# A change to a kernel

A Trainium2 kernel in raw Bass. Each change is traced through the code before it is run; then its result is given, and at the end why.

## The inputs

From the reference program:

~~~python
kernel_name = 'mk_flamingo_gated_d2_seqx_r8_9332f6'
~~~

The reference program's inputs, by name, type and shape:

~~~text
x: float32 [16, 128, 128]
ctx_512: float32 [16, 77, 64]
g_xattn: float32 [2]
g_ffn: float32 [2]
L0_xattn_Wq: float32 [128, 128]
L0_xattn_Wkv: float32 [256, 64]
L0_xattn_Wo: float32 [128, 128]
L0_ffn_gate_w: float32 [128, 8]
L0_ffn_w1: float32 [8, 128, 512]
L0_ffn_w2: float32 [8, 512, 128]
L1_xattn_Wq: float32 [128, 128]
L1_xattn_bq: float32 [128]
L1_xattn_Wk: float32 [64, 128]
L1_xattn_bk: float32 [128]
L1_xattn_Wv: float32 [64, 128]
L1_xattn_bv: float32 [128]
L1_xattn_Wo: float32 [128, 128]
L1_xattn_bo: float32 [128]
L1_ffn_Wr: float32 [8, 128]
L1_ffn_br: float32 [8]
L1_ffn_W1: float32 [8, 512, 128]
L1_ffn_b1: float32 [8, 512]
L1_ffn_W2: float32 [8, 128, 512]
L1_ffn_b2: float32 [8, 128]
L1_ffn_gamma: float32 [128]
L1_ffn_beta: float32 [128]
~~~

## The kernel

This version passes the check below. Parts that the changes do not touch are left out, as marked.

~~~python
from contextlib import ExitStack
import concourse.bass as bass
from concourse import mybir
F32 = mybir.dt.float32
I32 = mybir.dt.int32
U32 = mybir.dt.uint32
BF16 = mybir.dt.bfloat16
ALU = mybir.AluOpType
ACT = mybir.ActivationFunctionType
AX = mybir.AxisListType
P = 128
B = 16
D = 128
T = 128
KL = 77
C = 64
H = 16
HD = D // H
E = 8
F = 512
FC = F // P
EPS = 1e-5
SCALE = HD ** -0.5
NTOK = B * T
NPAIR = 2 * NTOK
REGION = P + NTOK
ROW = D + 2
NT = 39
UN = 4
VW = 18
VB = H * VW
VPAD = 32 - VW
G = 4
DEEP = 9
L_GROUPS = ((0, 2), (2, 6), (6, 10), (10, 14), (14, 16))
class Step:
    def __init__(self, c, i=None):
        self.c, self.i = c, i
    def back(self, n):
        return Step(self.c - n, self.i)
    def at(self, mult, add=0):
        v = self.c * mult + add
        return v if self.i is None else self.i * (UN * mult) + v
    def lap(self, n, mult, add=0):
        v = (self.c // n) * mult + add
        return v if self.i is None else self.i * (UN // n * mult) + v
    def slot(self, n):
        return self.c % n
class Stage:
    def __init__(self, sem, n, every=1, base=0):
        self.sem, self.n, self.every, self.base = sem, n, every, base
    def wait(self, eng, b, k=None):
        v = b.lap(self.every, self.n, self.base + (self.n if k is None else k))
        if not isinstance(v, int) or v > self.base:
            eng.wait_ge(self.sem, v)
class Ring:
    def __init__(self, sems, per, n=0):
        self.sems, self.per = sems, per
        self.done = [per * len(range(r, n, UN)) for r in range(UN)]
    def __getitem__(self, r):
        return self.sems[r]
    def wait(self, eng, b):
        r = b.slot(UN)
        v = b.lap(UN, self.per, self.per + self.done[r])
        if not isinstance(v, int) or v > self.done[r]:
            eng.wait_ge(self.sems[r], v)
def pipeline(eng, n, lead, deep, step):
    trips = (n - lead) // UN
    for s in range(lead):
        step(Step(s))
    with eng.Fori(0, trips) as i:
        for u in range(UN):
            step(Step(lead + u, i))
    for s in range(lead + trips * UN, n + deep):
        step(Step(s))
def build(nc, a, out):
    ctx = ExitStack()
    with ctx:
        def sb(name, shape, dt=F32):
            return ctx.enter_context(nc.sbuf_tensor(name, shape, dt))
        def sem(name):
            return ctx.enter_context(nc.semaphore(name))
# ... lines 83 to 95 left out
        def part(user, p, n, dt=F32):
            words = n if dt == F32 else n // 2
            o = taken[user]
            taken[user] += words
            assert o + words <= 5300
            ap = room[0:p, o:o + words]
            return ap if dt == F32 else ap.bitcast(dt)
# ... lines 103 to 162 left out
        ob = [sb(f"ob{r}", [P, 2, D]) for r in range(UN)]
        obx = wb1[:, :].rearrange("p (k b d) -> p k b d", k=2, b=B)
        mix = wa1[:, 0:B * D].rearrange("p (b d) -> p b d", b=B)
        nrm = wa1[:, B * D:2 * B * D].rearrange("p (b d) -> p b d", b=B)
        res = wa2[:, 0:B * D].rearrange("p (b d) -> p b d", b=B)
        lst = sb("lst", [P, 2, 6])
        lmv = sb("lmv", [P, B, 2])
        lrs = sb("lrs", [P, 4, B])
        ident = sb("ident", [P, P])
        identb = sb("identb", [P, P], BF16)
# ... lines 173 to 212 left out
        bank = [ctx.enter_context(nc.psum_tensor(f"bank{i}", [P, 512], F32)) for i in range(8)]
        xg_dram = nc.dram_tensor("xg_rows", [E * REGION, ROW], F32, kind="Internal").ap()
        o_dram = [nc.dram_tensor(f"o_rows{l}", [NPAIR + NT * P, D], F32, kind="Internal").ap() for l in range(2)]
        ld = {k: sem("ld_" + k) for k in
              ("x0", "x1", "x2", "x3", "ctx", "w0", "g0", "w1", "wa1", "wa2", "wb1", "wb2", "bias")}
        phase = sem("phase")
        const = sem("const")
        own = {e: sem("own_" + e) for e in ("pool", "dve", "act", "pe")}
        told = {k: sem("m_" + k) for k in
                ("ident", "rows", "vz", "consts", "tg", "ctxT", "ctxS", "wT", "w", "perm", "woT", "woS", "late") + tuple(
                    f"{k}{l}" for l in range(2) for k in ("k", "v", "kzd", "kza", "vd", "va", "count", "tiles"))}
        def tell(eng, name):
            eng.sem_inc(told[name], 1)
        def hear(eng, name):
            eng.wait_ge(told[name], 1)
        counts = {e: 0 for e in own}
        def linker(eng, name):
            def link(ins):
                counts[name] += 1
                ins.then_inc(own[name], 1)
                eng.wait_ge(own[name], counts[name])
            return link
        ONE = dict(cmb=2, ln1=2, rs1=3, xn=1, t1=1, c1=1, q=1, qe=1, sc=4, mx=4, mp=2, mt=1, mtc=1, st=4, ex=4,
                   pv=4, od=1, ot=1, rc=2, nt=1, ns=1, wo=1, x2=1,
                   xt=1, xtc=1, id=3, wc=1, m1=1, act=FC, m2=1, oc=1)
        PAIR = dict(f1=4, rs2=2, f2=2, t2=1, c2=1, lg=1, f3=9, ew=1, rk=1, f4=9)
        both = {k: sem(f"s_{k}") for k in ONE | PAIR}
        per_tile = ("xt", "xtc", "id", "wc", "m1", "act", "m2", "oc")
        layers = [
            {k: Stage(both[k], n, 1, l * n * (NT if k in per_tile else 0 if k == "cmb" else B)) for k, n in ONE.items()}
            | {k: Stage(both[k], n, 2, l * n * (B // 2)) for k, n in PAIR.items()}
            for l in range(2)]
        l_row = [sem(f"l_row{g}") for g in range(4)]
        l_sum, l_mv, l_rs = sem("l_sum"), sem("l_mv"), sem("l_rs")
        l_nrm, l_gam, l_res = sem("l_nrm"), sem("l_gam"), sem("l_res")
        l_store, l_bet = sem("l_store"), sem("l_bet")
        def rings(name, per, n):
            sems = [sem(f"{name}{r}") for r in range(UN)]
            return [Ring(sems, per, l * n) for l in range(2)]
        s_xg = rings("s_xg", 16, NT)
        s_os = rings("s_os", 16, NT)
        s_ob = rings("s_ob", 32, B)[0]
        s_sc = [sem(f"s_sc{r}") for r in range(2)]
        SC_LAYER = 64 * B // 4
        block = ctx.enter_context(nc.Block())
        def end_phase(eng):
            eng.drain().then_inc(phase, 1)
        def apart(eng):
            eng.nop(nofuse=True)
        def seq(b):
            return slice(b.c * D, (b.c + 1) * D)
        def live(b):
            return 0 <= b.c < B
        def steps(step):
            for s in range(B + DEEP):
                step(Step(s))
        def by_group(ap, o):
            return ap[:, :].rearrange("p (g r) -> p g r", g=G)[:, :, o:o + G]
        def live_pair(b):
            return b.c % 2 == 1 and live(b)
        def row(v):
            return v.rearrange("(o d) -> o d", o=1)
        LATE = [
# ... lines 276 to 286 left out
        def tile_live(t):
            return t.i is not None or 0 <= t.c < NT
        @block.sync
        def _(sp):
            def load(dst, src, key):
                sp.dma_start(dst, src).then_inc(ld[key], 16)
            load(ctx_nat[:, :, :], a["ctx_512"].rearrange("b k c -> k b c"), "ctx")
            load(wkv_nat[:, :, :], a["L0_xattn_Wkv"].rearrange("(s o) c -> o s c", s=2), "w0")
# ... lines 295 to 303 left out
            def load_rest():
                load(wa1[:, :].rearrange("p (e f) -> p e f", e=E), a["L0_ffn_w1"].rearrange("e d f -> d e f"), "wa1")
                load(wa2[:, :].rearrange("p (e c d) -> p e c d", e=E, c=FC),
                     a["L0_ffn_w2"].rearrange("e (c p) d -> p e c d", p=P), "wa2")
                with nc.allow_non_contiguous_dma(reason="two biases of 128 numbers, reordered"):
                    for dst, src in LATE:
                        load(dst, src, "w1")
                load(wb1[:, :].rearrange("p (e c d) -> p e c d", e=E, c=FC),
                     a["L1_ffn_W1"].rearrange("e (c p) d -> p e c d", p=P), "wb1")
                load(wb2[:, :].rearrange("p (e f) -> p e f", e=E), a["L1_ffn_W2"].rearrange("e d f -> d e f"), "wb2")
            def attention():
                S = layers[1]
                for c in range(B):
                    s = Step(c)
                    S["cmb"].wait(sp, s.back(UN))
                    for k in range(2):
                        sp.dma_start(ob[s.slot(UN)][:, k, :], o_dram[0][k * NTOK + c * T:k * NTOK + (c + 1) * T, :])\
                            .then_inc(s_ob[s.slot(UN)], 16)
            def load_tiles(l):
                S = layers[l]
                hear(sp, f"tiles{l}")
                for r in range(2):
                    sp.wait_ge(s_sc[r], 64 + SC_LAYER * (l + 1))
                row = sp.alloc_register(f"row{l}")
                def tile(t):
                    S["xt"].wait(sp, t.back(UN))
                    apart(sp)
                    S["id"].wait(sp, t.back(UN))
                    apart(sp)
                    sp.reg_load(row, r_row[0:1, bass.ds(t.at(1), 1)])
                    r = sp.snap(row, min_val=0, max_val=E * REGION - P)
                    sp.dma_start(xg[t.slot(UN)][:, :], xg_dram[bass.ds(r, P), :]).then_inc(s_xg[l][t.slot(UN)], 16)
                pipeline(sp, NT, UN, 0, tile)
            load_rest()
            load_tiles(0)
            sp.wait_ge(phase, 8)
            attention()
            hear(sp, "late")
            layers[1]["ex"].wait(sp, Step(B - 1))
            load(b2_rows.rearrange("p (e f) -> p e f", e=E)[:, :, 0:D], a["L1_ffn_b2"].partition_broadcast(P), "bias")
            load_tiles(1)
            sp.wait_ge(phase, 16)
            def pair_rows(k, g):
                return o_dram[1][k * NTOK + 4 * g * T:k * NTOK + 4 * (g + 1) * T, :].rearrange("(b p) d -> p b d", b=4)
            for g in range(4):
                for k in range(2):
                    sp.dma_start(obx[:, k, 4 * g:4 * (g + 1), :], pair_rows(k, g)).then_inc(l_row[g], 16)
            for b in range(0, B, 2):
                sp.wait_ge(l_res, b + 2)
                sp.dma_start(out[b:b + 2].rearrange("b p d -> p b d"), res[:, b:b + 2, :]).then_inc(l_store, 16)
            sp.wait_ge(l_store, 16 * B // 2)
        @block.gpsimd
        def _(pool):
            link = linker(pool, "pool")
            def fill(out_, pattern, base, mult, keep=ALU.not_equal, value=1.0):
                link(pool.affine_select(out=out_, in_=out_, compare_op=keep, fill=value, base=base,
                                        pattern=pattern, channel_multiplier=mult))
            def iota(out_, pattern, base, mult):
                pool.iota(out_, pattern=pattern, base=base, channel_multiplier=mult,
                          allow_small_or_imprecise_dtypes=True).then_inc(own["pool"], 1)
                counts["pool"] += 1
            link(pool.memset(ident[:, :], 0.0))
            fill(ident[:, :], [[-1, P]], 0, 1)
            tell(pool, "ident")
            link(pool.memset(rows[:, :, :], 1.0))
            fill(rows[:, :, :], [[-HD, G], [-32, G]], 0, 1, ALU.is_ge, 0.0)
            fill(rows[:, :, :], [[HD, G], [32, G]], HD - 1, -1, ALU.is_ge, 0.0)
            link(pool.memset(zero_row[:, :], 0.0))
            link(pool.memset(ctxT[C:C + 1, :], 1.0))
            tell(pool, "rows")
            link(pool.memset(v_x[:, :], 0.0))
            for g in range(G):
                link(pool.memset(v_h[:, :, 4 * g:4 * g + 4, 16 + g % 2:17 + g % 2], 1.0))
            tell(pool, "vz")
            link(pool.memset(mhalf[:, :], -0.5))
# ... lines 379 to 382 left out
            one = of_head[:, 6 * G:7 * G]
            link(pool.tensor_tensor(four, pair[:, :, 0, :], pair[:, :, 1, :], ALU.add))
            link(pool.tensor_tensor(two, four[:, 0:2, :], four[:, 2:4, :], ALU.add))
            link(pool.tensor_tensor(one, two[:, 0, :], two[:, 1, :], ALU.add))
            link(pool.tensor_scalar(less[:, :, :], one.unsqueeze(2).to_broadcast([P, G, KL]), -1.0, None, ALU.mult))
            for r in range(2):
                link(pool.memset(mxp[r][:, :], 0.0))
# ... lines 390 to 408 left out
            def rsqrt(stage_, b, out_, tmp, var, exp_):
                apart(pool)
                pool.tensor_scalar(tmp, var, EPS, None, ALU.add).then_inc(stage_.sem, 1)
                stage_.wait(pool, b, 1)
                pool.tensor_tensor(out_, tmp, exp_, ALU.pow).then_inc(stage_.sem, 1)
            def attention(l):
                S = layers[l]
                def scatter(b, j, ks=(0, 1)):
                    at = b.c - 1 + j
                    for k in ks:
                        pool.indirect_dma_start(
                            out=xg_dram, in_=xfa[:, at, :], in_offset=None,
                            out_offset=bass.IndirectOffsetOnAxis(ap=slots[:, at, k:k + 1], axis=0),
                        ).then_inc(s_sc[b.c // 2 % 2], 16)
                def step(s):
# ... lines 424 to 439 left out
                    if live(b2):
                        r = b2.slot(2)
                        hi = by_group(mxp[r], 0)
                        lo = by_group(mxp[r], G)
                        m = mx[r][:, :].rearrange("p (i j) -> p i j", i=G)
                        S["mx"].wait(pool, b2)
                        S["mt"].wait(pool, b2.back(2))
                        pool.tensor_copy(hi, m).then_inc(S["mp"].sem, 1)
                        S["mp"].wait(pool, b2, 1)
                        pool.tensor_tensor(lo, m, hi, ALU.subtract).then_inc(S["mp"].sem, 1)
                    if live_pair(b8):
                        S["f4"].wait(pool, b8, 4)
                        S["f2"].wait(pool, b8)
                        scatter(b8, 0, (0,))
                        if b8.c == B - 1:
                            scatter(b8, 0, (1,))
                            scatter(b8, 1)
                    if live_pair(b9) and b9.c < B - 1:
                        scatter(b9, 0, (1,))
                        scatter(b9, 1)
                return step
            def scatter_tiles(l):
                S = layers[l]
                def tile(t):
                    S["oc"].wait(pool, t)
                    S["id"].wait(pool, t)
                    apart(pool)
                    pool.indirect_dma_start(
                        out=o_dram[l], in_=o_sb[t.slot(UN)][:, :], in_offset=None,
                        out_offset=bass.IndirectOffsetOnAxis(ap=ids[t.slot(UN)][:, :], axis=0),
                    ).then_inc(s_os[l][t.slot(UN)], 16)
                pipeline(pool, NT, UN, 0, tile)
                for r in range(UN):
                    pool.wait_ge(s_os[l][r], s_os[l].done[r] + 16 * len(range(r, NT, UN)))
            for l in range(2):
                steps(attention(l))
                end_phase(pool)
                pool.wait_ge(phase, 4 + 8 * l)
                scatter_tiles(l)
                end_phase(pool)
                pool.wait_ge(phase, 8 + 8 * l)
            def finish(b):
                pool.wait_ge(l_nrm, b + 1)
                pool.tensor_tensor(nrm[:, b, :], nrm[:, b, :], gam[:, :], ALU.mult).then_inc(l_gam, 1)
                pool.wait_ge(l_gam, b + 1)
                pool.tensor_tensor(res[:, b, :], nrm[:, b, :], x[:, b * D:(b + 1) * D], ALU.add).then_inc(l_res, 1)
            pool.wait_ge(l_bet, 1)
            for n, (lo, hi) in enumerate(L_GROUPS):
                eps_, r_, q_, nq = (lrs[:, k, lo:hi] for k in range(4))
                pool.wait_ge(l_mv, hi)
                pool.tensor_scalar(eps_, lmv[:, lo:hi, 1], EPS, None, ALU.add).then_inc(l_rs, 1)
                pool.wait_ge(l_rs, 4 * n + 1)
                pool.tensor_tensor(r_, eps_, mhalf[:, 0:hi - lo], ALU.pow).then_inc(l_rs, 1)
                pool.wait_ge(l_rs, 4 * n + 2)
                pool.tensor_tensor(q_, lmv[:, lo:hi, 0], r_, ALU.mult).then_inc(l_rs, 1)
                pool.wait_ge(l_rs, 4 * n + 3)
                pool.tensor_scalar(nq, q_, -1.0, None, ALU.mult).then_inc(l_rs, 1)
                for b in range(*(L_GROUPS[n - 1] if n else (0, 0))):
                    finish(b)
            for b in range(*L_GROUPS[-1]):
                finish(b)
        @block.tensor
        def _(pe):
            link = linker(pe, "pe")
            def mm(out_, lhsT, rhs, start=True, stop=True):
                return pe.matmul(out_, lhsT, rhs, start=start, stop=stop)
            def tr(out_, in_, n, idn=ident):
                return pe.transpose(out_, in_, idn[0:n, 0:n])
            def set_up(l):
                if l == 0:
                    hear(pe, "ident")
                    pe.wait_ge(ld["w0"], 16 * 3)
                    tr(bank[0][:, 0:P], w_nat[:, 0, :], P)
                    tr(bank[0][0:C, P:2 * P], wkv_nat[:, 0, :], P)
                    link(tr(bank[0][0:C, 2 * P:3 * P], wkv_nat[:, 1, :], P))
                    tell(pe, "wT")
                    pe.wait_ge(ld["ctx"], 16)
                    for b in range(B):
                        ins = tr(bank[2 + b // 6][0:C, b % 6 * KL:(b % 6 + 1) * KL], ctx_nat[:, b, :], KL)
                    link(ins)
                    tell(pe, "ctxT")
                    hear(pe, "w")
                    hear(pe, "rows")
                    hear(pe, "ctxS")
                    k0, v_banks = 5, (2, 3, 4, 0)
                else:
                    pe.wait_ge(ld["w1"], 16 * len(LATE))
                    S = layers[0]
                    S["x2"].wait(pe, Step(B - 1))
# ... lines 529 to 532 left out
                for g in range(3):
                    n = min(6, B - 6 * g) * KL
                    ins = mm(bank[k0 + g][:, 0:n], wk[l][:, :], ctxT[:, 6 * g * KL:6 * g * KL + n])
                link(ins)
# ... lines 537 to 545 left out
            def attention(l):
                S = layers[l]
                def scores_for_max(b, gs):
                    S["qe"].wait(pe, b)
                    if b.c == 0 and 0 in gs:
                        hear(pe, f"kzd{l}")
                        hear(pe, f"kza{l}")
                    for g in gs:
                        S["ex"].wait(pe, b.back(1), g + 1)
                        rows32 = slice(32 * g, 32 * g + 32)
                        mm(bank[g][:, 0:G * KL], q_s[b.slot(2)][rows32, :],
                           kz[rows32, :, b.c * KL:(b.c + 1) * KL]).then_inc(S["sc"].sem, 1)
                def keep_clock(n):
                    for _ in range(n):
                        mm(bank[5][:, 2 * T:4 * T], identb[:, :], wide[:, :])
                def scores(b, js):
                    for j in js:
                        for g in range(G):
                            if j == 0:
                                S["mx"].wait(pe, b, g + 1)
                            rows32 = slice(32 * g, 32 * g + 32)
                            mm(bank[g][0:KL, j * T:(j + 1) * T], kz[rows32, j, b.c * KL:(b.c + 1) * KL],
                               q_s[b.slot(2)][rows32, :], j == 0, False)
                def less_max(b):
                    S["mtc"].wait(pe, b)
                    for j in range(G):
                        for g in range(G):
                            rows32 = slice(32 * g, 32 * g + 32)
                            ins = mm(bank[g][0:KL, j * T:(j + 1) * T], less[rows32, j, :], mxs[rows32, :],
                                     False, j == G - 1)
                            if j == G - 1:
                                ins.then_inc(S["st"].sem, 1)
# ... lines 578 to 590 left out
                def step(s):
# ... lines 592 to 605 left out
                    if live(b3):
                        S["mp"].wait(pe, b3)
                        S["qe"].wait(pe, Step(min(b3.c + 1, B - 1)))
                        tr(bank[4][:, 2 * P:2 * P + T // 2].bitcast(BF16), mxp[b3.slot(2)][:, :], P, identb)\
                            .then_inc(S["mt"].sem, 1)
# ... lines 611 to 624 left out
                    if live(b5):
                        S["ns"].wait(pe, b5)
                        ins = mm(bank[6][:, 3 * P:4 * P], ons[:, :], wo[l][:, :], True, l == 0)
                        if l == 1:
                            ins = mm(bank[6][:, 3 * P:4 * P], one_row[:, :], bo_row[:, :], False, True)
                        ins.then_inc(S["wo"].sem, 1)
                    if live(b1):
# ... lines 632 to 644 left out
                    if live_pair(b7):
                        S["f3"].wait(pe, b7, 8)
                        r0, r1 = bank[7][:, 272:280], bank[7][:, 280:288]
                        mm(r0, tri[:, :], mb[:, 0, :], True, False)
                        mm(r0, onesb[:, :], cum[:, :], False, True)
                        mm(r1, tri[:, :], mb[:, 1, :], True, False)
                        mm(r1, onesb[:, :], mb[:, 0, :], False, False)
                        mm(r1, onesb[:, :], cum[:, :], False, True).then_inc(S["rk"].sem, 1)
                return step
            def experts(l):
                S = layers[l]
                e_reg = [pe.alloc_register(f"expert{l}_{k}") for k in range(UN)]
                def load_expert(t):
                    apart(pe)
                    pe.reg_load(e_reg[t.slot(UN)], r_exp[0:1, bass.ds(t.at(1), 1)])
                def expert_of(t):
                    return pe.snap(e_reg[t.slot(UN)], min_val=0, max_val=(E - 1) * F)
                def step(s):
                    t1, t2 = s.back(1), s.back(2)
                    if tile_live(s):
                        s_xg[l].wait(pe, s)
                        S["xtc"].wait(pe, s.back(1))
                        tr(bank[0][:, 0:P], xg[s.slot(UN)][:, 0:D], P).then_inc(S["xt"].sem, 1)
                        load_expert(s)
                    if tile_live(t1):
                        S["xtc"].wait(pe, t1)
                        S["act"].wait(pe, t1.back(2))
                        bk = bank[1 + t1.slot(2)]
                        S["wc"].wait(pe, t1)
                        for c in range(FC):
                            ins = mm(bk[:, c * P:(c + 1) * P], w1s[t1.slot(2)][:, c * P:(c + 1) * P],
                                     xgT[t1.slot(2)][:, :])
                        ins.then_inc(S["m1"].sem, 1)
                    if tile_live(t2):
                        S["oc"].wait(pe, t2.back(2))
                        bk, e2 = bank[5 + t2.slot(2)], expert_of(t2)
                        for c in range(FC):
                            S["act"].wait(pe, t2, c + 1)
                            ins = mm(bk[:, 0:D], hidT[t2.slot(2)][:, c * P:(c + 1) * P],
                                     wa2[:, bass.ds(e2 + c * D, D)], c == 0, c == FC - 1)
                        ins.then_inc(S["m2"].sem, 1)
                return step
            set_up(0)
            hear(pe, "woS")
            hear(pe, "consts")
            pe.wait_ge(ld["g0"], 16 * 3)
            for l in range(2):
                S = layers[l]
                steps(attention(l))
                S["f4"].wait(pe, Step(B - 1), 6)
                link(mm(bank[7][:, 0:E], onesb[:, :], cum[:, :]))
                tell(pe, f"count{l}")
                if l == 0:
                    set_up(1)
                    pe.wait_ge(ld["wa1"], 16)
                    pe.wait_ge(ld["wa2"], 16)
                else:
                    pe.wait_ge(ld["wb1"], 16)
                    pe.wait_ge(ld["wb2"], 16)
                    for g in range(2 * E):
                        src = (wb1 if g < E else wb2)[:, g % E * F:(g % E + 1) * F]
                        if g >= 4:
                            pe.wait_ge(w_copied, g - 3)
                        for c in range(FC):
                            ins = tr(bank[g % 4][:, c * P:(c + 1) * P], src[:, c * P:(c + 1) * P], P)
                        ins.then_inc(w_turned, 1)
                end_phase(pe)
                pe.wait_ge(phase, 4 + 8 * l)
                pipeline(pe, NT, 8, 2, experts(l))
                end_phase(pe)
                pe.wait_ge(phase, 8 + 8 * l)
        @block.scalar
        def _(act):
            link = linker(act, "act")
            def copy(out_, in_):
                return act.activation(out_, in_, ACT.Copy)
            def heads(l, c, g, src):
                return copy(v_h[:, 4 * c:4 * c + 4, G * g:G * g + G, HD * (g % 2):HD * (g % 2) + HD],
                            src.rearrange("p (b g j d) -> p g b j d", b=4, g=G, j=G)[:, g])
            def set_up(l):
                if l == 0:
                    hear(act, "ctxT")
                    for g in range(3):
                        n = min(6, B - 6 * g) * KL
                        link(copy(ctxT[0:C, 6 * g * KL:6 * g * KL + n], bank[2 + g][0:C, 0:n]))
                    tell(act, "ctxS")
                    hear(act, "perm")
                    act.wait_ge(ld["g0"], 16 * 3)
                    link(act.activation(tg[:, :], g_in[:, :], ACT.Tanh))
                    tell(act, "tg")
                    chunks, k0, v_banks = (1,), 5, (2, 3, 4, 0)
                else:
                    chunks, k0, v_banks = (0, 1, 2), 0, (3, 4, 5, 6)
                hear(act, f"k{l}")
                for g in chunks:
                    n = min(6, B - 6 * g) * KL
                    for j in range(G):
                        link(act.activation(kz[:, j, 6 * g * KL:6 * g * KL + n], bank[k0 + g][:, 0:n], ACT.Identity,
# ... lines 743 to 759 left out
            def attention(l):
                S = layers[l]
                def exps(b, g):
                    S["st"].wait(act, b, g + 1)
                    S["pv"].wait(act, b.back(2), g + 1)
                    act.activation(probs[b.slot(2)][g][:, :], bank[g][0:KL, :], ACT.Exp).then_inc(S["ex"].sem, 1)
# ... lines 766 to 813 left out
            def experts(l):
                S = layers[l]
                func = ACT.Gelu_apprx_tanh if l == 0 else ACT.Relu
                c_reg = [act.alloc_register(f"column{l}_{k}") for k in range(UN)]
                def step(s):
                    if tile_live(s):
                        S["xt"].wait(act, s)
                        S["m1"].wait(act, s.back(2))
                        copy(xgT[s.slot(2)][:, :], bank[0][:, 0:P]).then_inc(S["xtc"].sem, 1)
                    t = s.back(1)
                    if tile_live(t):
                        S["m1"].wait(act, t)
                        S["m2"].wait(act, t.back(2))
                        bk, hid = bank[1 + t.slot(2)], hidT[t.slot(2)]
                        if l == 0:
                            act.activation(hid[:, :], bk[:, :], func).then_inc(S["act"].sem, FC)
                        else:
                            act.reg_load(c_reg[t.slot(UN)], r_col[0:1, bass.ds(t.at(1), 1)])
                            e4 = act.snap(c_reg[t.slot(UN)], min_val=0, max_val=(E - 1) * FC)
                            for c in range(FC):
                                act.activation(hid[:, c * P:(c + 1) * P], bk[:, c * P:(c + 1) * P], func,
                                               bias=b1_cols[:, bass.ds(e4 + c, 1)]).then_inc(S["act"].sem, 1)
                return step
            set_up(0)
            hear(act, "consts")
            for l in range(2):
                if l == 1:
                    hear(act, "late")
                steps(attention(l))
                if l == 0:
                    set_up(1)
                else:
                    for g in range(2 * E):
                        act.wait_ge(w_turned, g + 1)
                        dst = (wa1 if g < E else wa2)[:, g % E * F:(g % E + 1) * F]
                        copy(dst, bank[g % 4][:, :]).then_inc(w_copied, 1)
                end_phase(act)
                act.wait_ge(phase, 4 + 8 * l)
                pipeline(act, NT, 8, 1, experts(l))
                end_phase(act)
                act.wait_ge(phase, 8 + 8 * l)
            for n, (lo, hi) in enumerate(L_GROUPS):
                act.wait_ge(l_rs, 4 * n + 4)
                for b in range(lo, hi):
                    act.activation(nrm[:, b, :], mix[:, b, :], ACT.Identity, scale=lrs[:, 1, b:b + 1],
                                   bias=lrs[:, 3, b:b + 1]).then_inc(l_nrm, 1)
        @block.vector
        def _(_dve):
            dve = nc.vector
            link = linker(dve, "dve")
            def bc3(ap, n):
                return ap.unsqueeze(1).to_broadcast([P, n, ap.shape[1]])
            def inner(ap, n):
                return ap.unsqueeze(2).to_broadcast([P, ap.shape[1], n])
            def order_heads(dst, src):
                for k in range(2):
                    link(dve.tensor_copy(dst.rearrange("p (k i c d) -> p k c i d", k=2, i=4, c=2)[:, k],
                                         src.rearrange("p (k c i d) -> p k c i d", k=2, i=4, c=2)[:, k]))
            def heads(c, g, src):
                return dve.tensor_copy(v_h[:, 4 * c:4 * c + 4, G * g:G * g + G, HD * (g % 2):HD * (g % 2) + HD],
                                       src.rearrange("p (b g j d) -> p g b j d", b=4, g=G, j=G)[:, g])
            def set_up(l):
                if l == 0:
                    link(dve.memset(wk[0][C:C + 1, :], 0.0))
                    link(dve.memset(wv[0][C:C + 1, :], 0.0))
                    hear(dve, "wT")
                    link(dve.tensor_copy(wk[0][0:C, :], bank[0][0:C, P:2 * P]))
                    link(dve.tensor_copy(wq[0][:, :], bank[0][:, 0:P]))
                    link(dve.tensor_copy(wv[0][0:C, :], bank[0][0:C, 2 * P:3 * P]))
# ... lines 883 to 889 left out
                    for g in (0, 2):
                        n = min(6, B - 6 * g) * KL
                        for j in range(G):
                            link(dve.tensor_scalar(kz[:, j, 6 * g * KL:6 * g * KL + n], bank[5 + g][:, 0:n],
                                                   mask[:, j:j + 1], None, ALU.mult))
                    tell(dve, "kzd0")
                    v_banks = (2, 3, 4, 0)
# ... lines 897 to 905 left out
            def late():
                link(dve.tensor_scalar(bqs[:, :], bq[:, :], SCALE, None, ALU.mult))
                link(dve.tensor_scalar(gam[:, :], gam[:, :], tg[:, 3:4], None, ALU.mult))
                link(dve.tensor_scalar(bet[:, :], bet[:, :], tg[:, 3:4], None, ALU.mult))
                tell(dve, "late")
            def norm_stats(stage_, b, src, st_, mv_, k0):
                apart(dve)
                dve.bn_stats(st_, src).then_inc(stage_.sem, 1)
                stage_.wait(dve, b, k0 + 1)
                apart(dve)
                dve.bn_aggr(mv_, st_).then_inc(stage_.sem, 1)
            def attention(l):
                S = layers[l]
                def step(s):
                    b2, b5, b7, b8 = (s.back(n) for n in (2, 5, 7, 8))
                    if live(s):
                        if l == 1:
                            cm = S["cmb"]
                            s_ob.wait(dve, s)
                            for k in range(2):
                                if k:
                                    cm.wait(dve, s, 1)
                                dve.scalar_tensor_tensor(x[:, seq(s)], ob[s.slot(UN)][:, k, :],
                                                         w01g[:, 2 * s.c + k:2 * s.c + k + 1], x[:, seq(s)],
                                                         ALU.mult, ALU.add).then_inc(cm.sem, 1)
                            cm.wait(dve, s, 2)
                        elif s.c % 4 == 0:
# ... lines 933 to 945 left out
                    if live_pair(b8):
                        f4, c = S["f4"], b8.c
                        S["rk"].wait(dve, b8)
                        dve.tensor_tensor(rk[:, :, :], bank[7][:, 272:288].rearrange("p (j e) -> p j e", j=2),
                                          bc3(regoff[:, :], 2), ALU.add).then_inc(f4.sem, 1)
                        f4.wait(dve, b8, 1)
                        dve.tensor_tensor(pick[:, :, :].rearrange("p (j k) e -> p k j e", k=2),
# ... lines 953 to 956 left out
                        with nc.allow_low_precision(reason="row numbers, exact in float32 and int32"):
                            dve.tensor_reduce(slots[:, c - 1:c + 1, :].rearrange("p j k -> p (j k)"), pick[:, :, :],
                                              AX.X, ALU.add).then_inc(f4.sem, 1)
                        dve.tensor_copy(xfa[:, c - 1:c + 1, D + 1], ei[:, :, 0]).then_inc(f4.sem, 1)
                        dve.tensor_tensor(cum[:, :], cum[:, :], mb[:, 0, :], ALU.add).then_inc(f4.sem, 1)
                        f4.wait(dve, b8, 5)
                        dve.tensor_tensor(cum[:, :], cum[:, :], mb[:, 1, :], ALU.add).then_inc(f4.sem, 1)
                        S["ew"].wait(dve, b8)
                        dve.tensor_scalar(gden[:, :], gexp[:, :], 1.0, None, ALU.add).then_inc(f4.sem, 1)
                        f4.wait(dve, b8, 7)
                        wv_ = w01[:, 2 * (c - 1):2 * (c + 1)].rearrange("p (j k) -> p j k", j=2)
# ... lines 968 to 970 left out
                    if live_pair(b7):
# ... lines 972 to 977 left out
                        else:
                            dve.tensor_tensor(lg[:, :, :], raw, bc3(br[:, :], 2), ALU.add).then_inc(f3.sem, 1)
                        f3.wait(dve, b7, 1)
                        for j in range(2):
# ... lines 982 to 992 left out
                        ohv = oh[:, :, :].rearrange("p (j k) e -> p j k e", k=2)
                        dve.tensor_tensor(mb[:, :, :], ohv[:, :, 0, :], ohv[:, :, 1, :], ALU.add).then_inc(f3.sem, 1)
                        dve.tensor_tensor(gap[:, :], top[:, :, 1], top[:, :, 0], ALU.subtract).then_inc(f3.sem, 1)
                    def maxima(gs):
                        r = b2.slot(2)
                        S["mp"].wait(dve, b2.back(2))
                        for g in gs:
                            S["sc"].wait(dve, b2, g + 1)
                            dve.tensor_reduce(mx[r][:, G * g:G * g + G],
                                              bank[g][:, 0:G * KL].rearrange("p (j k) -> p j k", j=G),
                                              AX.X, ALU.max).then_inc(S["mx"].sem, 1)
                    if live(b2):
                        maxima((0, 1))
                    if live(b5):
                        S["wo"].wait(dve, b5)
                        dve.scalar_tensor_tensor(x[:, seq(b5)], bank[6][:, 3 * P:4 * P], tg[:, l:l + 1], x[:, seq(b5)],
                                                 ALU.mult, ALU.add).then_inc(S["x2"].sem, 1)
                    if live(b2):
                        maxima((2, 3))
# ... lines 1012 to 1021 left out
            def route(l):
                tt, ts = dve.tensor_tensor, dve.tensor_scalar
                def total(out_, in_):
                    link(dve.tensor_reduce(out_, in_, AX.X, ALU.add))
                hear(dve, f"count{l}")
                link(dve.tensor_copy(nE[:, :], bank[7][:, 0:E]))
# ... lines 1028 to 1039 left out
                link(tt(t_j[:, :], iotat[:, :], t_f[:, :], ALU.subtract))
                link(ts(t_j[:, :], t_j[:, :], float(P), None, ALU.mult))
                link(ts(t_n[:, :], t_n[:, :], float(-P), None, ALU.add))
                link(tt(t_rel[:, :], t_j[:, :], t_n[:, :], ALU.min))
                link(ts(t_ec[:, :], t_e[:, :], float(E - 1), None, ALU.min))
                link(dve.scalar_tensor_tensor(t_row[:, :], t_ec[:, :], float(REGION), t_rel[:, :], ALU.mult, ALU.add))
                link(ts(r_row[:, :], t_row[:, :], float(P), None, ALU.add))
                link(ts(r_exp[:, :], t_ec[:, :], float(F), None, ALU.mult))
                link(dve.scalar_tensor_tensor(t_valid[:, :], t_rel[:, :], iotap[:, :], t_j[:, :], ALU.add, ALU.is_ge))
                link(tt(t_alt[:, :], t_valid[:, :], altbase[:, :], ALU.mult))
                link(tt(t_alt[:, :], altbase[:, :], t_alt[:, :], ALU.subtract))
                tell(dve, f"tiles{l}")
                if l == 1:
                    link(ts(r_col[:, :], t_ec[:, :], float(FC), None, ALU.mult))
            def experts(l):
                S = layers[l]
                w_reg = [dve.alloc_register(f"w_expert{l}_{k}") for k in range(UN)]
                def step(s):
                    if tile_live(s):
                        dve.reg_load(w_reg[s.slot(UN)], r_exp[0:1, bass.ds(s.at(1), 1)])
                        e = dve.snap(w_reg[s.slot(UN)], min_val=0, max_val=(E - 1) * F)
                        S["m1"].wait(dve, s.back(2))
                        apart(dve)
                        dve.tensor_copy(w1s[s.slot(2)][:, :], wa1[:, bass.ds(e, F)]).then_inc(S["wc"].sem, 1)
                    t = s.back(1)
                    if tile_live(t):
                        r, idt = t.slot(UN), S["id"]
                        s_xg[l].wait(dve, t)
                        b = t.back(UN)
                        s_os[l].wait(dve, b)
                        one = bass.ds(t.at(1), 1)
                        dve.tensor_scalar(idf[:, 0:1], xg[r][:, D + 1:D + 2], t_e[:, one], float(NTOK),
                                          ALU.not_equal, ALU.mult).then_inc(idt.sem, 1)
                        idt.wait(dve, t, 1)
                        dve.tensor_tensor(idf[:, 1:2], idf[:, 0:1], xg[r][:, D:D + 1], ALU.add).then_inc(idt.sem, 1)
                        idt.wait(dve, t, 2)
                        dve.tensor_scalar(ids[r][:, :], idf[:, 1:2], t_valid[:, one], t_alt[:, one],
                                          ALU.mult, ALU.add).then_inc(idt.sem, 1)
                    t = s.back(2)
                    if tile_live(t):
                        S["m2"].wait(dve, t)
                        b = t.back(UN)
                        s_os[l].wait(dve, b)
                        o, src = o_sb[t.slot(UN)][:, :], bank[5 + t.slot(2)][:, 0:D]
                        if l == 0:
                            ins = dve.tensor_copy(o, src)
                        else:
                            e = dve.snap(w_reg[t.slot(UN)], min_val=0, max_val=(E - 1) * F)
                            ins = dve.tensor_tensor(o, src, b2_rows[:, bass.ds(e, D)], ALU.add)
                        ins.then_inc(S["oc"].sem, 1)
                return step
            set_up(0)
            hear(dve, "consts")
            hear(dve, "tg")
            for l in range(2):
                link(dve.memset(cum[:, :], 0.0))
                if l == 1:
                    link(dve.tensor_scalar(w01g[:, :], w01[:, :], tg[:, 2:3], None, ALU.mult))
                steps(attention(l))
                S = layers[l]
                S["f4"].wait(dve, Step(B - 1))
                S["x2"].wait(dve, Step(B - 1))
                route(l)
                if l == 0:
                    set_up(1)
                end_phase(dve)
                dve.wait_ge(phase, 4 + 8 * l)
                if l == 1:
                    dve.wait_ge(ld["bias"], 16)
                pipeline(dve, NT, 8, 2, experts(l))
                end_phase(dve)
                if l == 0:
                    dve.wait_ge(ld["w1"], 16 * len(LATE))
                    late()
                else:
                    xv = x[:, :].rearrange("p (b d) -> p b d", b=B)
                    link(dve.tensor_tensor(xv, xv, bet[:, :].unsqueeze(1).to_broadcast([P, B, D]), ALU.add))
                    dve.sem_inc(l_bet, 1)
                dve.wait_ge(phase, 8 + 8 * l)
            for b in range(B + 1):
                if b < B:
                    dve.wait_ge(l_row[b // 4], 32)
                    dve.scalar_tensor_tensor(mix[:, b, :], obx[:, 0, b, :], w01[:, 2 * b:2 * b + 1],
                                             xfa[:, b, 0:D], ALU.mult, ALU.add).then_inc(l_sum, 1)
                if b >= 1:
                    dve.wait_ge(l_sum, 3 * b)
                    dve.bn_aggr(lmv[:, b - 1, :], lst[:, (b - 1) % 2, :]).then_inc(l_mv, 1)
                if b < B:
                    dve.wait_ge(l_sum, 3 * b + 1)
                    dve.scalar_tensor_tensor(mix[:, b, :], obx[:, 1, b, :], w01[:, 2 * b + 1:2 * b + 2],
                                             mix[:, b, :], ALU.mult, ALU.add).then_inc(l_sum, 1)
                    dve.wait_ge(l_sum, 3 * b + 2)
                    dve.bn_stats(lst[:, b % 2, :], mix[:, b, :]).then_inc(l_sum, 1)
NAMES = ["x", "ctx_512", "g_xattn", "g_ffn", "L0_xattn_Wq", "L0_xattn_Wkv", "L0_xattn_Wo", "L0_ffn_gate_w", "L0_ffn_w1",
         "L0_ffn_w2", "L1_xattn_Wq", "L1_xattn_bq", "L1_xattn_Wk", "L1_xattn_bk", "L1_xattn_Wv", "L1_xattn_bv",
         "L1_xattn_Wo", "L1_xattn_bo", "L1_ffn_Wr", "L1_ffn_br", "L1_ffn_W1", "L1_ffn_b1", "L1_ffn_W2", "L1_ffn_b2",
         "L1_ffn_gamma", "L1_ffn_beta"]
def kernel(**inputs):
    import numpy as _np
    import concourse.bacc as _bacc
    from concourse import mybir as _mybir
    from concourse.bass_utils import run_bass_kernel_spmd as _run
    nc = _bacc.Bacc("TRN2", target_bir_lowering=False, num_devices=1)
    arrays, args = {}, {}
    for name in NAMES:
        v = _np.ascontiguousarray(inputs[name])
        arrays[f"in_{name}"] = v
        args[name] = nc.dram_tensor(f"in_{name}", v.shape, _mybir.dt.from_np(v.dtype), kind="ExternalInput").ap()
    out = nc.dram_tensor("out_0", (B, T, D), _mybir.dt.float32, kind="ExternalOutput").ap()
    build(nc, args, out)
    r = _run(nc, [arrays], core_ids=[0])
    return r.results[0]["out_0"]
~~~

## The check

Each version is built for the chip and then run in the instruction-level simulator with its race detector on. The run must end, and the outputs must be finite and agree with the reference within bounds. A version can fail by a data race, a semaphore race, a deadlock, NaN or inf, wrong values, a read of memory that it has not written, or a refusal by the build. The simulator fills memory that was never written with NaN and refuses most reads of bytes that still belong to an earlier tile.

## Change 1, to the kernel above

~~~diff
--- before.py
+++ after.py
@@ -33,6 +33,8 @@
 G = 4
 DEEP = 9
 L_GROUPS = ((0, 2), (2, 6), (6, 10), (10, 14), (14, 16))
+L_LOADS = ((0, 2), (2, 4), (4, 8), (8, 12), (12, 16))
+L_ADDS = (2, 5, 7, 10, 13, 14, 15)
 class Step:
     def __init__(self, c, i=None):
         self.c, self.i = c, i
@@ -242,8 +244,9 @@
             {k: Stage(both[k], n, 1, l * n * (NT if k in per_tile else 0 if k == "cmb" else B)) for k, n in ONE.items()}
             | {k: Stage(both[k], n, 2, l * n * (B // 2)) for k, n in PAIR.items()}
             for l in range(2)]
-        l_row = [sem(f"l_row{g}") for g in range(4)]
+        l_row = [sem(f"l_row{g}") for g in range(len(L_LOADS))]
         l_sum, l_mv, l_rs = sem("l_sum"), sem("l_mv"), sem("l_rs")
+        l_nq, l_add = sem("l_nq"), sem("l_add")
         l_nrm, l_gam, l_res = sem("l_nrm"), sem("l_gam"), sem("l_res")
         l_store, l_bet = sem("l_store"), sem("l_bet")
         def rings(name, per, n):
@@ -342,14 +345,19 @@
             layers[1]["ex"].wait(sp, Step(B - 1))
             load(b2_rows.rearrange("p (e f) -> p e f", e=E)[:, :, 0:D], a["L1_ffn_b2"].partition_broadcast(P), "bias")
             load_tiles(1)
-            sp.wait_ge(phase, 16)
-            def pair_rows(k, g):
-                return o_dram[1][k * NTOK + 4 * g * T:k * NTOK + 4 * (g + 1) * T, :].rearrange("(b p) d -> p b d", b=4)
-            for g in range(4):
+            for r in range(UN):
+                sp.wait_ge(s_os[1][r], s_os[1].done[r] + 16 * len(range(r, NT, UN)))
+            def pair_rows(k, lo, hi):
+                return o_dram[1][k * NTOK + lo * T:k * NTOK + hi * T, :].rearrange("(b p) d -> p b d", p=P)
+            for g, (lo, hi) in enumerate(L_LOADS):
                 for k in range(2):
-                    sp.dma_start(obx[:, k, 4 * g:4 * (g + 1), :], pair_rows(k, g)).then_inc(l_row[g], 16)
+                    sp.dma_start(obx[:, k, lo:hi, :], pair_rows(k, lo, hi)).then_inc(l_row[g], 16)
             for b in range(0, B, 2):
-                sp.wait_ge(l_res, b + 2)
+                by_dve = len([c for c in L_ADDS if c < b + 2])
+                if b + 2 > by_dve:
+                    sp.wait_ge(l_res, b + 2 - by_dve)
+                if by_dve:
+                    sp.wait_ge(l_add, by_dve)
                 sp.dma_start(out[b:b + 2].rearrange("b p d -> p b d"), res[:, b:b + 2, :]).then_inc(l_store, 16)
             sp.wait_ge(l_store, 16 * B // 2)
         @block.gpsimd
@@ -476,24 +484,22 @@
                 end_phase(pool)
                 pool.wait_ge(phase, 4 + 8 * l)
                 scatter_tiles(l)
-                end_phase(pool)
-                pool.wait_ge(phase, 8 + 8 * l)
+                if l == 0:
+                    end_phase(pool)
+                    pool.wait_ge(phase, 8)
             def finish(b):
                 pool.wait_ge(l_nrm, b + 1)
                 pool.tensor_tensor(nrm[:, b, :], nrm[:, b, :], gam[:, :], ALU.mult).then_inc(l_gam, 1)
-                pool.wait_ge(l_gam, b + 1)
-                pool.tensor_tensor(res[:, b, :], nrm[:, b, :], x[:, b * D:(b + 1) * D], ALU.add).then_inc(l_res, 1)
+                if b not in L_ADDS:
+                    pool.wait_ge(l_gam, b + 1)
+                    pool.tensor_tensor(res[:, b, :], nrm[:, b, :], x[:, b * D:(b + 1) * D], ALU.add).then_inc(l_res, 1)
             pool.wait_ge(l_bet, 1)
             for n, (lo, hi) in enumerate(L_GROUPS):
-                eps_, r_, q_, nq = (lrs[:, k, lo:hi] for k in range(4))
+                eps_, r_ = (lrs[:, k, lo:hi] for k in range(2))
                 pool.wait_ge(l_mv, hi)
                 pool.tensor_scalar(eps_, lmv[:, lo:hi, 1], EPS, None, ALU.add).then_inc(l_rs, 1)
-                pool.wait_ge(l_rs, 4 * n + 1)
+                pool.wait_ge(l_rs, 2 * n + 1)
                 pool.tensor_tensor(r_, eps_, mhalf[:, 0:hi - lo], ALU.pow).then_inc(l_rs, 1)
-                pool.wait_ge(l_rs, 4 * n + 2)
-                pool.tensor_tensor(q_, lmv[:, lo:hi, 0], r_, ALU.mult).then_inc(l_rs, 1)
-                pool.wait_ge(l_rs, 4 * n + 3)
-                pool.tensor_scalar(nq, q_, -1.0, None, ALU.mult).then_inc(l_rs, 1)
                 for b in range(*(L_GROUPS[n - 1] if n else (0, 0))):
                     finish(b)
             for b in range(*L_GROUPS[-1]):
@@ -711,8 +717,9 @@
                 end_phase(pe)
                 pe.wait_ge(phase, 4 + 8 * l)
                 pipeline(pe, NT, 8, 2, experts(l))
-                end_phase(pe)
-                pe.wait_ge(phase, 8 + 8 * l)
+                if l == 0:
+                    end_phase(pe)
+                    pe.wait_ge(phase, 8)
         @block.scalar
         def _(act):
             link = linker(act, "act")
@@ -850,10 +857,11 @@
                 end_phase(act)
                 act.wait_ge(phase, 4 + 8 * l)
                 pipeline(act, NT, 8, 1, experts(l))
-                end_phase(act)
-                act.wait_ge(phase, 8 + 8 * l)
+                if l == 0:
+                    end_phase(act)
+                    act.wait_ge(phase, 8)
             for n, (lo, hi) in enumerate(L_GROUPS):
-                act.wait_ge(l_rs, 4 * n + 4)
+                act.wait_ge(l_nq, n + 1)
                 for b in range(lo, hi):
                     act.activation(nrm[:, b, :], mix[:, b, :], ACT.Identity, scale=lrs[:, 1, b:b + 1],
                                    bias=lrs[:, 3, b:b + 1]).then_inc(l_nrm, 1)
@@ -1107,18 +1115,26 @@
                 if l == 1:
                     dve.wait_ge(ld["bias"], 16)
                 pipeline(dve, NT, 8, 2, experts(l))
-                end_phase(dve)
-                if l == 0:
+                if l == 0:
+                    end_phase(dve)
                     dve.wait_ge(ld["w1"], 16 * len(LATE))
                     late()
+                    dve.wait_ge(phase, 8)
                 else:
                     xv = x[:, :].rearrange("p (b d) -> p b d", b=B)
                     link(dve.tensor_tensor(xv, xv, bet[:, :].unsqueeze(1).to_broadcast([P, B, D]), ALU.add))
                     dve.sem_inc(l_bet, 1)
-                dve.wait_ge(phase, 8 + 8 * l)
+            def shift(n):
+                lo, hi = L_GROUPS[n]
+                dve.wait_ge(l_rs, 2 * n + 2)
+                dve.scalar_tensor_tensor(lrs[:, 3, lo:hi], lmv[:, lo:hi, 0], -1.0, lrs[:, 1, lo:hi],
+                                         ALU.mult, ALU.mult).then_inc(l_nq, 1)
+            def add(b):
+                dve.wait_ge(l_gam, b + 1)
+                dve.tensor_tensor(res[:, b, :], nrm[:, b, :], x[:, b * D:(b + 1) * D], ALU.add).then_inc(l_add, 1)
             for b in range(B + 1):
                 if b < B:
-                    dve.wait_ge(l_row[b // 4], 32)
+                    dve.wait_ge(l_row[[b < hi for lo, hi in L_LOADS].index(True)], 32)
                     dve.scalar_tensor_tensor(mix[:, b, :], obx[:, 0, b, :], w01[:, 2 * b:2 * b + 1],
                                              xfa[:, b, 0:D], ALU.mult, ALU.add).then_inc(l_sum, 1)
                 if b >= 1:
@@ -1130,6 +1146,13 @@
                                              mix[:, b, :], ALU.mult, ALU.add).then_inc(l_sum, 1)
                     dve.wait_ge(l_sum, 3 * b + 2)
                     dve.bn_stats(lst[:, b % 2, :], mix[:, b, :]).then_inc(l_sum, 1)
+                for n, (lo, hi) in enumerate(L_GROUPS):
+                    if b == min(hi + 1, B):
+                        shift(n)
+                for c in L_ADDS:
+                    hi = [h for l_, h in L_GROUPS if c < h][0]
+                    if b == min(hi + 5 + c % 2, B):
+                        add(c)
 NAMES = ["x", "ctx_512", "g_xattn", "g_ffn", "L0_xattn_Wq", "L0_xattn_Wkv", "L0_xattn_Wo", "L0_ffn_gate_w", "L0_ffn_w1",
          "L0_ffn_w2", "L1_xattn_Wq", "L1_xattn_bq", "L1_xattn_Wk", "L1_xattn_bk", "L1_xattn_Wv", "L1_xattn_bv",
          "L1_xattn_Wo", "L1_xattn_bo", "L1_ffn_Wr", "L1_ffn_br", "L1_ffn_W1", "L1_ffn_b1", "L1_ffn_W2", "L1_ffn_b2",
~~~

### Trace

1. Hunks in order.
- Constants `L_LOADS` (5 ranges) and `L_ADDS` (7 sequences).
- Semaphores: `l_row` goes from 4 to 5; `l_nq` and `l_add` are new.
- SP: the wait `phase >= 16` becomes four waits on `s_os[1]`. `pair_rows` takes `lo, hi`, and the stores wait on `l_res` and `l_add`.
- Pool: no layer-1 closing phase. `finish` leaves seven adds out, and the statistics take two instructions per group, so `l_rs` counts 2 per group.
- PE and ACT: no layer-1 closing phase. ACT waits on `l_nq`.
- DVE: no layer-1 closing phase. `shift(n)` writes `lrs[:, 3]`, `add(b)` writes `res`, and both sit in the last loop.

2. Phase counts. Layer 0 gives 4, then 8 from pool, PE, ACT and DVE. Layer 1 gives 12 before experts, and pool, PE, ACT and DVE wait for 12. No wait for 16 remains in SP, pool, PE, ACT or DVE, so none is orphaned. DVE in layer 0 still drains, runs `late()`, then waits for 8.

3. Does SP wait for the right scatter total? `done` for layer 1 at r=0 is 16*len(range(0,39,4)) = 160, plus another 160 gives 320. For r=3 it is 144+144 = 288. The scatters of both layers increment these semaphores by exactly those sums. The Trainium skill's DMA page says only the full increment means the data has landed; each wait asks for the complete total, so `o_dram[1]` is settled before `pair_rows` reads it.

4. Does the load into `obx` (all of `wb1`) overtake anything? PE's transposes of `wb1` come before its third drain, and pool starts scattering only after `phase >= 12`. Every scatter waits for `S["oc"]`, whose instruction follows DVE's wait on `m2`, which follows `act`, `m1` and `wc`. Once all 39 scatters have landed, PE's, ACT's and DVE's expert tiles are complete. This covers other buffers read in experts too. DVE's beta add may overlap the load, on `x` and `bet`. The aliasing of `room` is in left-out lines, but expert reads are over in any case.

5. Overwriting of `wa1` and `wa2` by `mix`, `nrm`, `res`. DVE writes `mix[:, 0]` after `l_row[0] >= 32`, hence after step 4's chain; its own reads of `wa1` ended before `wc`. ACT writes `nrm` after `l_nq`, which DVE raises later still. `res` is written after `l_gam`, which is later again than `l_nrm`. PE's last read of `wa2` finished at `m2` of tile 38. These accesses are ordered without phase 16.

6. `pair_rows` shapes. For (0,2): rows 0 to 255, `p=P` gives b=2, destination `[128, 2, 128]`. For (4,8): rows 512 to 1023, b=4. For (12,16): rows 1536 to 2047. With k=1, add 2048. Both transfers of a range raise one semaphore to 32, and DVE asks for 32. The index expression maps b=0,1 to 0, 2,3 to 1, 4..7 to 2, 8..11 to 3, 12..15 to 4. All 16 sequences are covered.

7. Statistics. Pool waits `l_mv >= hi`, writes `eps_`, waits `2n+1`, writes `r_` raising `2n+2`. DVE's `shift` waits `2n+2` and computes (mean * -1) * r, the same bits as the negated product. The immediate scalar form of `scalar_tensor_tensor` already appears with `float(REGION)`, and the operands are SBUF tensors on full partitions. Its read of DVE's own `lmv` is covered: `l_rs` follows pool's wait on `l_mv`. ACT's reads of `lrs[:, 1]`, `lrs[:, 3]` and `mix` are all behind `l_nq >= n+1`. `mhalf[:, 0:hi - lo]` is unchanged.

8. Can DVE wait inside its loop for something it has yet to produce? `shift` falls at b=3, 7, 11, 15, 16.
- shift(0), b=3: needs `l_mv >= 2`, raised by b=2.
- shift(1), b=7: needs `l_mv >= 6`, raised at b=6. No finish lies ahead of stats 1.
- shift(2), b=11: needs `l_mv >= 10` (b=10) and finish(0,1), which need ACT after shift(0).
- shift(3), b=15: needs 14 (b=14) and finish of 2..5, after shift(1).
- shift(4), b=16: needs 16, raised by the `bn_aggr` in the same iteration ahead of it, and finish of 6..9, after shift(2).
No cycle.

9. Adds. c=2: hi=6, b=11; c=5: b=12. Pool multiplies 2..5 after stats 2 (`l_mv >= 10`), and ACT needs shift(1), issued at b=7. c=7: hi=10 gives min(16,16)=16; its multiply follows stats 3 (`l_mv >= 14`). c=10, 13, 14, 15 also land at 16. The shift loop precedes the add loop, so shift(4) is issued first, and groups 3 and 4 can finish. Pool itself never waits on `l_add`.

10. Does the missing pool wait on `l_gam` leave an ambiguous wait? For b=2 the multiply raises `l_gam` to 3 and pool goes on to b=3. All increments come from pool. The Trainium skill's PSUM page calls its queue strict FIFO, and its GPSIMD page says an instruction completes only when all eight cores are done. A core finishes its share of N before N+1, so completion N+1 cannot precede N. Thus `l_gam >= 3` means sequence 2 is written. Consecutive pool instructions touch different `nrm` slices, so the skill's warning about cores reading stale partitions does not bite; where pool reads back its product, the wait stays.

11. Stores. Pool's adds are 0,1,3,4,6,8,9,11,12 (nine).
- b=0: `by_dve`=0, `l_res >= 2`.
- b=2: 1, so `l_res >= 3` (0,1,3) and `l_add >= 1` (2).
- b=6: 3, so `l_res >= 5` (through 6) and `l_add >= 3` (7).
- b=14: 7, so `l_res >= 9`, `l_add >= 7`.
DVE's adds are issued 2,5,7,10,13,14,15, ascending, on a strict FIFO queue. The final store wait is 16*8 = 128, from eight stores.

12. `x` and `gam`. DVE's `link` completes the beta add before `sem_inc(l_bet)`, and pool waits on it; DVE's `add` reads `x` after its own `link`. `gam` was scaled in `late()`, before that on DVE. Both hold without phase 16.

13. Does the space for semaphores hold? The printed ones come to about 117 before the change (the sweep pair included), 120 after, against the 256 on the core, of which some are reserved. SBUF is unchanged.

14. No fault is found. The riskiest new access is the load into `obx` with no barrier; it closes on SP's wait for all of `s_os[1]`, joined to `S["oc"].wait(pool, t)`. The likeliest residue is how the race detector treats the unwaited `l_gam` increments, which engine order supports. The forecast is a pass.

Verdict before the run: it passes the check (chance of passing: 92 in 100).

### Result

The version passed the check. It also gave the right result on a Trainium2 chip.

## Why change 1 passed

A near version deadlocked:

~~~text
DeadlockException: Deadlock detected!
simulate(): machine quiescent with 39 timeline(s) still parked — deadlock:
  core 0 I-10766: parked on SemWait { wait: SyncWait { sync_type: semaphore, id: 200, ant_name: Some("l_gam"), wait_mode: sem_ge_imm, wait_value: Some(3), wait_reg: None }, receive_overhead_ns: 7 }
  core 0 I-10843: parked on SemWait { wait: SyncWait { sync_type: semaphore, id: 97, ant_name: Some("barrier_Pool_Activation_PE_DVE_SP_release"), wait_mode: sem_ge_imm, wait_value: Some(1), wait_reg: None }, receive_overhead_ns: 12 }
[cut]
~~~

From that version to this one:

~~~diff
--- before.py
+++ after.py
@@ -1152,5 +1152,5 @@
                 for c in L_ADDS:
                     hi = [h for l_, h in L_GROUPS if c < h][0]
-                    if b == min(hi + 3 + c % 2, B):
+                    if b == min(hi + 5 + c % 2, B):
                         add(c)
 NAMES = ["x", "ctx_512", "g_xattn", "g_ffn", "L0_xattn_Wq", "L0_xattn_Wkv", "L0_xattn_Wo", "L0_ffn_gate_w", "L0_ffn_w1",
~~~

The tightest place is DVE's own queue. `add(2)` waits for `l_gam >= 3`, and that count depends on work DVE must issue first. Pool multiplies sequences 2 to 5 only in pass n=2, after `pool.wait_ge(l_mv, hi)` with hi=10. The tenth `l_mv` increment is the `bn_aggr` of DVE's iteration b=10.

In the passing version, `if b == min(hi + 5 + c % 2, B)` puts `add(2)` at 6+5+0 = 11, after that `bn_aggr`. ACT's third `l_nrm` needs only `shift(1)`, issued at b=7.

The near version has `hi + 3 + c % 2`, so `add(2)` falls at b=9. By then `l_mv` can reach only 9. Pool stays below 10, `l_gam` stays at 2 from sequences 0 and 1, and DVE never reaches b=10. The message fits: an instruction is parked on `l_gam` with wait value 3, exactly `add(2)`'s wait.

The other near-version positions close by count: `add(5)` at b=10 and `add(7)` at b=14 each follow the `bn_aggr` of the same iteration, and the rest fall at 16. They were not run apart from `add(2)`.

The rule comes from the code, with the Trainium skill's strict FIFO for VectorE: a wait must not stand ahead of the increment it depends on.

The trace in hindsight. The forecast was right. Steps 8 and 9 decided it: step 8 places `l_mv >= 10` at b=10, and step 9 places `add(2)` at b=11 behind pool's statistics pass n=2. The margin is one iteration for c=2; step 9 gives the positions without stating that margin. Recounted: the `s_os[1]` totals are 320 and 288, the store waits split nine and seven, and the printed semaphores are 117 before and 120 after. Step 4 leaves the aliasing of `room` to left-out lines, but its argument rests on finished expert reads. The simulator pass settles its race detector's view of the unwaited `l_gam` increments, the doubt in step 14. The chip run gave the right result, without proving every ordering.

To carry over. When part of a pipelined chain is moved onto the engine that also feeds it, find for each new wait the last increment it depends on through the other engines, and check that this engine issues that producer in an earlier position of its own queue.
